# A change to a kernel

A Trainium2 kernel in Tile for eight cores. Each change is traced through the code before it is run; then its result is given, and at the end why.

## The inputs

From the reference program:

~~~python
kernel_name = 'mk_adaln_d1_jaxref_r4_b65933'
~~~

The reference program's inputs, by name, type and shape, before any split over the cores:

~~~text
L0_attn_x: bfloat16 [1, 2048, 512]
L0_attn_Wq: bfloat16 [512, 512]
L0_attn_Wk: bfloat16 [128, 512]
L0_attn_Wv: bfloat16 [128, 512]
L0_attn_Wo: bfloat16 [512, 512]
L0_ffn_router_w: bfloat16 [512, 64]
L0_ffn_router_bias: bfloat16 [64]
L0_ffn_wg: bfloat16 [64, 512, 128]
L0_ffn_wu: bfloat16 [64, 512, 128]
L0_ffn_wd: bfloat16 [64, 128, 512]
L0_ffn_swg: bfloat16 [2, 512, 512]
L0_ffn_swu: bfloat16 [2, 512, 512]
L0_ffn_swd: bfloat16 [2, 512, 512]
L0_c: bfloat16 [1, 512]
L0_wmod: bfloat16 [512, 3072]
~~~

## The kernel

This version passes the check below. Parts that the changes do not touch are left out, as marked.

~~~python
import contextlib
import numpy as np
import ml_dtypes
import concourse.bass as bass
import concourse.tile as tile
from concourse import mybir
from concourse.libnrt import PhysicalAddress, get_dma_mask_from_physical, logical_to_physical_core_id
BF = mybir.dt.bfloat16
F32 = mybir.dt.float32
F16 = mybir.dt.float16
I32 = mybir.dt.int32
ACT = mybir.ActivationFunctionType
OP = mybir.AluOpType
AX = mybir.AxisListType
NCORE = 8
NEG = -1.0e30
W = 16
X = 8
NX = 8 * X
XU = X
WX = 4
BIG = 1024.0
GROUPS = [list(range(8))]
def input_shard_spec():
    return {}
# ... lines 26 to 47 left out
        for qt in range(2):
# ... lines 49 to 66 left out
    half = np.broadcast_to(np.concatenate([iw, ix])[None], (128, 1024 + NX * WX)).astype(np.float16)
# ... lines 68 to 74 left out
def kernel(tc, ins, outs):
# ... lines 76 to 87 left out
    NT = (128 - W) // WX
# ... lines 89 to 94 left out
    ):
        att_scope = tc.sbuf_pool(name="att", bufs=1)
        att = att_scope.__enter__()
        def psA(name, dt=F32):
            n = 1024 if dt == F32 else 2048
            return ps.tile([128, n], dt, tag="A", bufs=2, name=name)
        def psB(name, dt=F32):
            n = 512 if dt == F32 else 1024
            return ps.tile([128, n], dt, tag="B", bufs=4, name=name)
        nc.scalar.preload_act_table_set("natural_log_exp_and_others")
        wkr = att.tile([128, 2, 512], BF, name="wkr")
        wqr = att.tile([128, 4, 512], BF, tag="wqr", name="wqr")
        wm = [att.tile([128, 4, 512], BF, name="wm%d" % j) for j in range(6)]
        wmd = ins["L0_wmod"][:, :].rearrange("(p k) n -> p k n", k=4)
        def load_wm(j):
            nc.sync.dma_start(out=wm[j][:], in_=wmd[:, :, j * 512 : (j + 1) * 512])
        xt = wrk.tile([128, 5, 512], BF, tag="xt", name="xt")
        nc.vector.memset(xt[0:32, 4, :], 0.0)
        cT = wrk.tile([128, 4], BF, name="cT")
        nc.scalar.dma_start(out=cT[:], in_=ins["L0_c"][0, :].rearrange("(p k) -> p k", k=4))
        csh = cst.tile([128, 1313], BF, name="csh")
# ... lines 116 to 131 left out
        cco = cst.tile([128, 514 + NX], BF, name="cco")
# ... lines 133 to 138 left out
        wor = att.tile([128, 4, 512], BF, name="wor")
# ... lines 140 to 142 left out
        wd = wrk.tile([128, 8, 512], BF, name="wd")
        nc.sync.dma_start(out=wd[:], in_=ins["L0_ffn_wd"][bass.ds(mine, 8), :, :].rearrange("e f d -> f e d"))
        rwb = wrk.tile([128, 4, 64], BF, name="rwb")
        nc.sync.dma_start(out=rwb[:], in_=ins["L0_ffn_router_w"][:, :].rearrange("(p k) e -> p k e", k=4))
        rbias = cst.tile([128, 64], BF, name="rbias")
        nc.sync.dma_start(out=rbias[:], in_=ins["L0_ffn_router_bias"][None, :].to_broadcast([128, 64]))
        chf = cst.tile([128, 1024 + NX * WX], F16, name="chf")
# ... lines 150 to 152 left out
        ce = cst.tile([64, 64 + NX + NT + 1], F32, name="ce")
# ... lines 154 to 158 left out
        swg = wrk.tile([128, 2, 4, 512], BF, tag="swg", name="swg")
        nc.sync.dma_start(out=swg[:], in_=ins["L0_ffn_swg"][:, :, :].rearrange("s (p k) h -> p s k h", k=4))
        swu = wrk.tile([128, 2, 4, 512], BF, tag="swu", name="swu")
        nc.sync.dma_start(out=swu[:], in_=ins["L0_ffn_swu"][:, :, :].rearrange("s (p k) h -> p s k h", k=4))
        wgu = wrk.tile([128, 8, 2, 512], BF, name="wgu")
# ... lines 164 to 167 left out
        swd = wrk.tile([128, 8, 512], BF, name="swd")
# ... lines 169 to 179 left out
        mx = [att.tile([128, 128], BF, name="mx%d" % q) for q in range(2)]
        for qt in range(2):
            nc.gpsimd.memset(mx[qt][:], 0.0)
        zero = cst.tile([128, 512], BF, name="zero")
        nc.vector.memset(zero[:], 0.0)
        warm = psA("warm")
        def fill(ap, n):
            for _ in range(n):
                nc.tensor.matmul(ap, lhsT=zero[:, 0:128], rhs=zero[:, 0 : ap.shape[-1]], start=True, stop=True)
        fill(warm[:, 0:512], 13)
        eps = cst.tile([128, 1], F32, name="eps")
        nc.vector.memset(eps[:], 1e-5)
        cf = wrk.tile([128, 4], F32, name="cf")
        nc.vector.tensor_copy(cf[:], cT[:])
        ex = wrk.tile([128, 4], F32, name="ex")
        nc.scalar.activation(ex[:], cf[:], ACT.Exp, scale=-1.0)
        nc.vector.tensor_scalar(out=ex[:], in0=ex[:], scalar1=1.0, scalar2=None, op0=OP.add)
        rc = wrk.tile([128, 4], F32, name="rc")
        nc.vector.reciprocal(rc[:], ex[:])
        sc = wrk.tile([128, 4], F32, name="sc")
        nc.vector.tensor_tensor(out=sc[:], in0=cf[:], in1=rc[:], op=OP.mult)
        shl = wrk.tile([128, 4, 2], BF, name="shl")
        nc.vector.tensor_copy(shl[:, :, 0], sc[:])
        nc.vector.tensor_tensor(out=shl[:, :, 1], in0=sc[:], in1=shl[:, :, 0], op=OP.subtract)
        def mod_mm(pm, n, j, strided):
            for ch in range(4):
                cols = slice(ch, 512, 4) if strided else slice(ch * 128, ch * 128 + 128)
                for k in range(4):
                    nc.tensor.matmul(
                        pm[:, 8 * n + 2 * ch : 8 * n + 2 * ch + 2],
                        lhsT=wm[j][:, k, cols],
                        rhs=shl[:, k, :],
                        start=(k == 0),
                        stop=(k == 3),
                    )
        def mod_sum(pm, n, name):
            r = wrk.tile([128, 4 * n], F32, name=name)
            nc.vector.tensor_reduce(
                out=r[:], in_=pm[:, 0 : 8 * n].rearrange("p (c t) -> p c t", t=2), axis=AX.X, op=OP.add
            )
            return r
        mv1 = wrk.tile([128, 5, 2], F32, name="mv1")
        rs1 = wrk.tile([128, 5], F32, name="rs1")
        xn = att.tile([128, 5, 512], BF, name="xn")
        def ln1_stats(t):
            st = rot.tile([128, 6], F32, name="st1", bufs=4)
            n = 32 if t == 4 else 128
            nc.vector.bn_stats(st[0:n], xt[0:n, t, :])
            nc.vector.bn_aggr(mv1[0:n, t, :], st[0:n])
        def ln1_rstd(a, b):
            lnv = rot.tile([128, 5], F32, name="lnv")
            n = 32 if a == 4 else 128
            nc.scalar.activation(lnv[0:n, a:b], mv1[0:n, a:b, 1], ACT.Ln, bias=eps[0:n])
            nc.scalar.activation(rs1[0:n, a:b], lnv[0:n, a:b], ACT.Exp, scale=-0.5)
        nb1 = wrk.tile([128, 5], F32, name="nb1")
        def ln1_norm_act(t):
            nc.vector.tensor_scalar(
                out=nb1[:, t : t + 1], in0=mv1[:, t, 0:1], scalar1=rs1[:, t : t + 1], scalar2=-1.0, op0=OP.mult, op1=OP.mult
            )
            nc.scalar.activation(xn[:, t, :], xt[:, t, :], ACT.Identity, scale=rs1[:, t : t + 1], bias=nb1[:, t : t + 1])
        def ln1_norm(t, eng):
            n = 32 if t == 4 else 128
            eng.tensor_scalar(
                out=xn[0:n, t, :], in0=xt[0:n, t, :], scalar1=mv1[0:n, t, 0:1], scalar2=rs1[0:n, t : t + 1],
                op0=OP.subtract, op1=OP.mult,
            )
        wqT = att.tile([128, 4, 512], BF, name="wqT")
        hT = att.tile([128, 4, 544], BF, name="hT")
        wkT = att.tile([128, 4, 2, 128], BF, name="wkT")
        def wk_transpose():
            pt = psA("pt_wk", BF)
            for hh in range(2):
                for c in range(4):
                    nc.tensor.transpose(pt[:, hh * 1024 + c * 128 : hh * 1024 + (c + 1) * 128], wkr[:, hh, c:512:4], ident)
            nc.scalar.activation(
                wkT[:].rearrange("p c h n -> p h c n"),
                pt[:].rearrange("p (h n) -> p h n", h=2)[:, :, 0:512].rearrange("p h (c n) -> p h c n", c=4),
                ACT.Copy,
            )
        ph = [psB("pt_h", BF) for c in range(4)]
        def h_transpose(t):
            n = 32 if t == 4 else 128
            for c in range(4):
                nc.tensor.transpose(ph[c][:, t * 128 : t * 128 + n], xn[0:n, t, c:512:4], ident[0:n, 0:n])
# ... lines 264 to 280 left out
        ln1_norm(4, nc.vector)
        pm1 = psA("pm1")
        mod_mm(pm1, 0, 0, True)
        mod_mm(pm1, 1, 1, True)
# ... lines 285 to 287 left out
        h_transpose(4)
        pwq = psA("pt_wq", BF)
        for c in range(4):
            for t in range(4):
                nc.tensor.transpose(pwq[:, c * 512 + t * 128 : c * 512 + (t + 1) * 128], wqr[:, t, c:512:4], ident)
        def wqT_copy(c):
            wo_ = wqT[:, c, :].rearrange("p (g v d) -> p g v d", g=4, v=4)
            wi_ = pwq[:, c * 512 : (c + 1) * 512].rearrange("p (v g d) -> p g v d", g=4, v=4)
            if c < 2:
                nc.scalar.activation(wo_, wi_, ACT.Copy)
            else:
                nc.vector.tensor_copy(wo_, wi_)
        ca = wrk.tile([128, 4], F32, name="ca")
        nc.vector.tensor_scalar(out=ca[:], in0=m1[:, 4:8], scalar1=1.0, scalar2=None, op0=OP.add)
        for c in range(4):
            if c % 2 == 0:
                nc.vector.tensor_scalar(
                    out=hT[:, c, :], in0=ph[c][:, 0:544], scalar1=ca[:, c : c + 1], scalar2=m1[:, c : c + 1], op0=OP.mult, op1=OP.add
                )
            else:
                nc.scalar.activation(hT[:, c, :], ph[c][:, 0:544], ACT.Identity, scale=ca[:, c : c + 1], bias=m1[:, c : c + 1])
        for c in (0, 2, 1, 3):
            wqT_copy(c)
        kT = att.tile([128, 544], BF, name="kT")
        pk = psA("pk")
        fill(pk[:, 0:512], 1)
        for n0, n1 in ((0, 512), (512, 544)):
            for c in range(4):
                nc.tensor.matmul(pk[:, n0:n1], lhsT=wkT[:, c, 0, :], rhs=hT[:, c, n0:n1], start=(c == 0), stop=(c == 3))
        k0 = wrk.tile([128, 1], F32, name="k0")
        nc.vector.tensor_tensor(out=k0[:], in0=pk[:, 512:513], in1=cco[:, 513:514], op=OP.mult)
        nc.scalar.activation(kT[:, 256:512], pk[:, 256:512], ACT.Copy)
        keep = wrk.tile([128, 1], F32, name="keep")
        nc.gpsimd.tensor_copy(keep[:], cco[:, 512:513])
        for n0, n1 in ((0, 256), (512, 544)):
            nc.vector.tensor_scalar(out=kT[:, n0:n1], in0=pk[:, n0:n1], scalar1=keep[:], scalar2=k0[:], op0=OP.mult, op1=OP.add)
        qT = att.tile([128, 4, 256], BF, name="qT")
        for g2 in range(2):
# ... lines 326 to 337 left out
            if g2 == 0:
                nc.vector.tensor_scalar(out=qo, in0=pq[:], scalar1=float(1.0 / np.sqrt(32.0)), scalar2=None, op0=OP.mult)
            else:
                nc.scalar.activation(qo, pq[:], ACT.Copy, scale=float(1.0 / np.sqrt(32.0)))
        R = [att.tile([128, 512], BF, name="R%d" % q) for q in range(2)]
        pT = [att.tile([128, 3, 4, 512], BF, name="pT%d" % q) for q in range(2)]
        pTs = [att.tile([128, 512], BF, name="pTs%d" % q) for q in range(2)]
        x1 = wrk.tile([128, 2, 512], F32, name="x1")
        def max_unit(qt, u, fill=True):
            k2, g = u // 4, u % 4
            pA = psA("pS")
            base = qt * 128
            def s_mm(c0, c1, k0, start, stop):
                for kk in range(2):
                    r = slice(32 * (2 * k2 + kk), 32 * (2 * k2 + kk) + 32)
                    nc.tensor.matmul(
                        pA[:, kk * 512 + c0 : kk * 512 + c1],
                        lhsT=qT[r, g, base : base + 128],
                        rhs=kT[r, k0 : k0 + c1 - c0],
                        start=start,
                        stop=stop,
                    )
            if fill:
                for kk in range(2):
                    for _ in range(2):
                        nc.tensor.matmul(pA[:, kk * 512 + 388 : kk * 512 + 512], lhsT=zero[:, 0:128], rhs=zero[:, 0:124], start=True, stop=True)
            for kk in range(2):
                nc.tensor.matmul(pA[:, kk * 512 : kk * 512 + 256], lhsT=ident, rhs=mtri, start=True, stop=False)
            s_mm(0, 128, base + 256, False, False)
            s_mm(128, 256, base, False, True)
            s_mm(256, 384, base + 128, True, True)
            s_mm(384, 388, 512, True, True)
            c = 64 * k2 + g
            nc.vector.tensor_reduce(
                out=mx[qt][:, c : c + 33 : 32],
                in_=pA[:].rearrange("p (a b) -> p a b", a=2)[:, :, 0:388],
                axis=AX.X,
                op=OP.max,
                negate=True,
            )
        def max_end(qt, k2):
            pt = psB("pt_m", BF)
            r = slice(64 * k2, 64 * k2 + 64)
            nc.tensor.transpose(pt[r, 0:128], mx[qt][:, r], ident)
            nc.vector.scalar_tensor_tensor(
                out=R[qt][r, :].rearrange("p (g q) -> p g q", g=4),
                in0=pt[r, None, 0:128].to_broadcast([64, 4, 128]),
                scalar=csh[r, 1056:1057],
                in1=delta[r, :].rearrange("p (g q) -> p g q", g=4),
                op0=OP.add,
                op1=OP.mult,
            )
        def exp_unit(qt, u, wide):
            k2, kb = u // 3, u % 3
            key = (qt + kb) * 128
            var = 1 if qt + kb < 2 else 0
            if wide:
                pA = psA("pST")
                os = [pA[:, 0:512], pA[:, 512:1024]]
            else:
                os = [psB("pSTa")[:], psB("pSTb")[:]]
            for kk in range(2):
                r = slice(32 * (2 * k2 + kk), 32 * (2 * k2 + kk) + 32)
                nc.tensor.matmul(os[kk], lhsT=kT[r, key : key + 128], rhs=qT[r, :, qt * 128 : (qt + 1) * 128], start=True, stop=False)
            for kk in range(2):
                r = slice(32 * (2 * k2 + kk), 32 * (2 * k2 + kk) + 32)
                nc.tensor.matmul(os[kk], lhsT=onesL[r, var, :], rhs=R[qt][r, :], start=False, stop=True)
            if wide:
                nc.scalar.activation(pT[qt][:, kb, 2 * k2 : 2 * k2 + 2, :].rearrange("p a b -> p (a b)"), pA[:], ACT.Exp)
            else:
                for kk in range(2):
                    nc.scalar.activation(pT[qt][:, kb, 2 * k2 + kk, :], os[kk], ACT.Exp)
            if kb != 1:
                sg_ = 1 if kb == 0 else -1
                po = pT[qt][:, kb, 2 * k2 : 2 * k2 + 2, :].rearrange("p a (g q) -> p (a g) q", g=4)
                nc.gpsimd.affine_select(
                    out=po, in_=po, pattern=[[0, 8], [-sg_, 128]], compare_op=OP.is_ge, fill=0.0, base=-1 if kb == 0 else 0,
                    channel_multiplier=sg_,
                )
        def sink_unit(qt):
            pB = psB("pSs")
            for kv in range(4):
                r = slice(32 * kv, 32 * kv + 32)
                nc.tensor.matmul(
                    pB[r, :], lhsT=kT[r, 512:544], rhs=qT[r, :, qt * 128 : (qt + 1) * 128], start=True, stop=False
                )
            for kv in range(4):
                r = slice(32 * kv, 32 * kv + 32)
                nc.tensor.matmul(pB[r, :], lhsT=onesL[r, 0, 0:32], rhs=R[qt][r, :], start=False, stop=False)
            for kv in range(4):
                r = slice(32 * kv, 32 * kv + 32)
                nc.tensor.matmul(
                    pB[r, :], lhsT=ident[r, r], rhs=msink[r, qt, None, :].to_broadcast([32, 4, 128]), start=False, stop=True
                )
            nc.scalar.activation(pTs[qt][:], pB[:], ACT.Exp)
        YZ = {}
        def yz_alloc(qt):
            YZ[qt] = (psB("pY"), psB("pZ"))
        def yz_unit(qt, kb, first, last):
            pY, pZ = YZ[qt]
            for kv in range(4):
                r = slice(32 * kv, 32 * kv + 32)
                if kb < 3:
                    nc.tensor.matmul(pZ[r, :], lhsT=ones32, rhs=pT[qt][:, kb, kv, :], start=first, stop=last)
                else:
                    nc.tensor.matmul(pZ[r, :], lhsT=ones32[r, :], rhs=pTs[qt][r, :], start=first, stop=last)
            for kv in range(4):
                r = slice(32 * kv, 32 * kv + 32)
                if kb < 3:
                    nc.tensor.matmul(pY[r, :], lhsT=V[:, qt + kb, r], rhs=pT[qt][:, kb, kv, :], start=first, stop=last)
                else:
                    nc.tensor.matmul(pY[r, :], lhsT=V[r, 4, 0:32], rhs=pTs[qt][r, :], start=first, stop=last)
        def att_out(qt):
            pY, pZ = YZ[qt]
            lz = rot.tile([128, 512], F32, name="lz", bufs=1)
            nc.scalar.activation(lz[:], pZ[:], ACT.Ln)
            rec = rot.tile([128, 512], F32, name="rec", bufs=1)
            nc.scalar.activation(rec[:], lz[:], ACT.Exp, scale=-1.0)
            yT = rot.tile([128, 4, 128], BF, name="yT")
            nc.vector.tensor_tensor(out=yT[:].rearrange("p g q -> p (g q)"), in0=pY[:], in1=rec[:], op=OP.mult)
            return yT
        def wo_transpose(g):
            pt = psB("pt_wo", BF)
            for t in range(4):
                nc.tensor.transpose(pt[:, t * 128 : (t + 1) * 128], wop[:, t, g, :], ident)
            nc.scalar.activation(woT[:, g, :], pt[:, 0:512], ACT.Copy)
        def mod_part(pm, n, j, strided, chs):
            for ch in chs:
                cols = slice(ch, 512, 4) if strided else slice(ch * 128, ch * 128 + 128)
                for k in range(4):
                    nc.tensor.matmul(
                        pm[:, 8 * n + 2 * ch : 8 * n + 2 * ch + 2],
                        lhsT=wm[j][:, k, cols],
                        rhs=shl[:, k, :],
                        start=(k == 0),
                        stop=(k == 3),
                    )
        max_unit(0, 0)
        pm2 = psB("pm2")
        mod_part(pm2, 0, 2, False, (0, 1))
        max_unit(0, 1)
        V = att.tile([128, 5, 128], BF, name="V")
        pv = psB("pv")
        for t in range(4):
            for c in range(4):
                nc.tensor.matmul(
                    pv[:, t * 128 : (t + 1) * 128], lhsT=hT[:, c, t * 128 : (t + 1) * 128], rhs=wkT[:, c, 1, :], start=(c == 0), stop=(c == 3)
                )
        nc.scalar.activation(V[:, 0:4, :].rearrange("p t n -> p (t n)"), pv[:], ACT.Copy)
        mod_part(pm2, 0, 2, False, (2, 3))
        m2 = mod_sum(pm2, 1, "m2")
        sgn = wrk.tile([128, 4], F32, name="sgn")
        nc.gpsimd.tensor_scalar(out=sgn[:], in0=m2[:], scalar1=0.0, scalar2=-0.5, op0=OP.is_ge, op1=OP.add)
        ab = wrk.tile([128, 4], F32, name="ab")
        nc.gpsimd.tensor_tensor(out=ab[:], in0=m2[:], in1=sgn[:], op=OP.mult)
        nc.gpsimd.tensor_scalar(out=ab[:], in0=ab[:], scalar1=0.125, scalar2=4.0, op0=OP.max, op1=OP.mult)
        gab = wrk.tile([128, 4], F32, name="gab")
        nc.gpsimd.tensor_tensor(out=gab[:], in0=ab[:], in1=sgn[:], op=OP.mult)
        pv4 = psB("pv4")
        for c in range(4):
            for kv in range(4):
                r = slice(32 * kv, 32 * kv + 32)
                nc.tensor.matmul(pv4[r, 0:32], lhsT=hT[:, c, 512:544], rhs=wkT[:, c, 1, r], start=(c == 0), stop=(c == 3))
        nc.scalar.activation(V[:, 4, 0:32], pv4[:, 0:32], ACT.Copy)
        woT = wrk.tile([128, 4, 512], BF, tag="woT", name="woT")
        wop = att.tile([128, 4, 4, 128], BF, tag="wqr", name="wop")
        for t in range(4):
            nc.scalar.activation(
                wop[:, t, :, :].rearrange("p g (v d) -> p g v d", v=4),
                wor[:, t, :].rearrange("p (v g d) -> p g v d", v=4, g=4),
                ACT.Copy,
                scale=gab[:, t : t + 1],
            )
        elh = wrk.tile([64, 1], F16, name="elh")
        nc.gpsimd.tensor_copy(elh[:], elc)
        one64 = wrk.tile([64, 1], F16, name="one64")
        nc.gpsimd.memset(one64[:], 1.0)
        identf = cst.tile([128, 128], F32, name="identf")
        nc.gpsimd.tensor_copy(identf[:], ident)
        rwf = wrk.tile([128, 4, 64], F32, name="rwf")
        nc.gpsimd.tensor_copy(rwf[:], rwb[:])
        max_unit(0, 2)
        max_unit(0, 3)
        pgb = psB("pgb")
        def gb_mm(k):
            for i in range(2):
                nc.tensor.matmul(
                    pgb[:], lhsT=shl[:, k, i : i + 1].to_broadcast([128, 128]), rhs=wm[5][:, k, :],
                    start=(k == 0 and i == 0), stop=(k == 3 and i == 1),
                )
        max_unit(0, 4)
        gb_mm(0)
        max_end(0, 0)
        max_unit(0, 5, False)
        exp_unit(0, 0, False)
        gb_mm(1)
        max_unit(0, 6, False)
        exp_unit(0, 1, False)
        gb_mm(2)
        max_unit(0, 7, False)
        gb_mm(3)
        gb = wrk.tile([128, 512], F32, name="gb")
        gbs = rot.tile([128, 512], F32, tag="rec", bufs=1, name="gbs")
        nc.vector.tensor_scalar(out=gbs[:], in0=pgb[:], scalar1=0.0, scalar2=-0.5, op0=OP.is_ge, op1=OP.add)
        nc.vector.tensor_tensor(out=gb[:], in0=pgb[:], in1=gbs[:], op=OP.mult)
        exp_unit(0, 2, False)
        max_unit(1, 0)
        max_end(0, 1)
        nc.vector.scalar_tensor_tensor(out=gb[:], in0=gb[:], scalar=0.125, in1=gbs[:], op0=OP.max, op1=OP.mult)
        nc.gpsimd.tensor_scalar(out=gb[:], in0=gb[:], scalar1=4.0, scalar2=None, op0=OP.mult)
        pm3 = psB("pm3")
        mod_part(pm3, 0, 3, True, (0, 1))
        max_unit(1, 1)
        exp_unit(0, 3, False)
        mod_part(pm3, 0, 3, True, (2, 3))
        max_unit(1, 2)
        exp_unit(0, 4, False)
        mod_part(pm3, 1, 4, True, (0, 1))
        max_unit(1, 3)
        exp_unit(0, 5, False)
        mod_part(pm3, 1, 4, True, (2, 3))
        m3 = mod_sum(pm3, 2, "m3")
        sb_ = m3[:, 0:4]
        cb_ = wrk.tile([128, 4], F32, name="cb_")
        nc.vector.tensor_scalar(out=cb_[:], in0=m3[:, 4:8], scalar1=1.0, scalar2=None, op0=OP.add)
        sbh = wrk.tile([128, 4, 2], BF, name="sbh")
        nc.vector.tensor_copy(sbh[:, :, 0], sb_)
        nc.vector.tensor_tensor(out=sbh[:, :, 1], in0=sb_, in1=sbh[:, :, 0], op=OP.subtract)
        rwm = wrk.tile([128, 4, 64], F32, name="rwm")
        for k in range(4):
            nc.gpsimd.tensor_scalar(out=rwm[:, k, :], in0=rwf[:, k, :], scalar1=cb_[:, k : k + 1], scalar2=None, op0=OP.mult)
        sink_unit(0)
        max_unit(1, 4)
        max_end(1, 0)
        for g in range(4):
            wo_transpose(g)
        max_unit(1, 5)
        exp_unit(1, 0, False)
        yz_alloc(0)
        yz_unit(0, 0, True, False)
        max_unit(1, 6, False)
        exp_unit(1, 1, False)
        yz_unit(0, 1, False, False)
        yz_unit(0, 2, False, False)
        max_unit(1, 7, False)
        exp_unit(1, 2, False)
        yz_unit(0, 3, False, True)
        max_end(1, 1)
        psbw = psB("psbw")
        for k in range(4):
            for i in range(2):
                nc.tensor.matmul(
                    psbw[:, 0:64], lhsT=sbh[:, k, i : i + 1].to_broadcast([128, 128]), rhs=rwb[:, k, :],
                    start=(k == 0 and i == 0), stop=(k == 3 and i == 1),
                )
        sbw = wrk.tile([128, 64], F32, name="sbw")
        nc.vector.tensor_copy(sbw[:], psbw[:, 0:64])
        def wd_scale(i, eng):
            eng.tensor_tensor(out=wd[:, i, :], in0=wd[:, i, :], in1=gb[:], op=OP.mult)
        mv2 = wrk.tile([128, 2, 2], F32, name="mv2")
        xn2 = wrk.tile([128, 2, 512], F32, tag="xn2", name="xn2")
        xn2b = wrk.tile([128, 2, 512], BF, name="xn2b")
        h2f = wrk.tile([128, 2, 512], F32, tag="h2f", name="h2f")
        h2b = wrk.tile([128, 4, 256], BF, name="h2b")
        lg = wrk.tile([128, 2, 64], F32, name="lg")
        t8 = wrk.tile([128, 2, 8], F32, name="t8")
        sel = wrk.tile([128, 2, 64], BF, name="sel")
        comb = wrk.tile([128, 2, 64], BF, name="comb")
        rk = wrk.tile([128, 2, 64], F16, name="rk")
        O = wrk.tile([128, 2, 1024], BF, tag="O", name="O")
        rkTb = wrk.tile([64, 2, 128], F32, name="rkTb")
        cnt = wrk.tile([64, 2], BF, name="cnt")
        cnta = wrk.tile([64, 8, 2], BF, name="cnta")
        def wo_x1(qt, yT):
            pO = psB("pO")
            for g in range(4):
                nc.tensor.matmul(pO[:], lhsT=yT[:, g, :], rhs=woT[:, g, :], start=(g == 0), stop=(g == 3))
            nc.vector.tensor_tensor(out=x1[:, qt, :], in0=pO[:], in1=xt[:, 2 + qt, :], op=OP.add)
        rss = {}
        def ln2_a(h):
            st = rot.tile([128, 6], F32, name="st2")
            nc.vector.bn_stats(st[:], x1[:, h, :])
            nc.vector.bn_aggr(mv2[:, h, :], st[:])
            lnv = rot.tile([128, 1], F32, name="lnv2")
            nc.scalar.activation(lnv[:], mv2[:, h, 1:2], ACT.Ln, bias=eps[:])
            rs = rot.tile([128, 1], F32, name="rs2")
            nc.scalar.activation(rs[:], lnv[:], ACT.Exp, scale=-0.5)
            rss[h] = rs
        def ln2_b(h):
            nc.vector.tensor_scalar(
                out=xn2[:, h, :], in0=x1[:, h, :], scalar1=mv2[:, h, 0:1], scalar2=rss[h][:], op0=OP.subtract, op1=OP.mult
            )
            (nc.gpsimd if h == 0 else nc.vector).tensor_copy(xn2b[:, h, :], xn2[:, h, :])
        def h2_transpose(h):
            pt = psB("pt_h2")
            for c in range(4):
                nc.tensor.transpose(pt[:, c * 128 : (c + 1) * 128], xn2[:, h, c:512:4], identf[:])
            nc.scalar.activation(h2f[:, h, 0:256], pt[:, 0:256], ACT.Copy)
            nc.vector.tensor_copy(h2f[:, h, 256:512], pt[:, 256:512])
            for c in range(4):
                nc.gpsimd.tensor_scalar(
                    out=h2b[:, c, h * 128 : (h + 1) * 128], in0=h2f[:, h, c * 128 : (c + 1) * 128],
                    scalar1=cb_[:, c : c + 1], scalar2=sb_[:, c : c + 1], op0=OP.mult, op1=OP.add,
                )
        nms = {}
        def router_a(h):
            pl = psB("pl")
            for c in range(4):
                nc.tensor.matmul(pl[:, 0:64], lhsT=h2f[:, h, c * 128 : (c + 1) * 128], rhs=rwm[:, c, :], start=(c == 0), stop=(c == 3))
            nc.vector.tensor_tensor(out=lg[:, h, :], in0=pl[:, 0:64], in1=sbw[:], op=OP.add)
            lb = rot.tile([128, 64], F32, name="lb")
            nc.vector.tensor_tensor(out=lb[:], in0=lg[:, h, :], in1=rbias[:], op=OP.add)
            nc.vector.max(t8[:, h, :], lb[:])
            nm = rot.tile([128, 1], F32, name="nm")
            nms[h] = nm
            nc.vector.tensor_scalar(out=sel[:, h, :], in0=lb[:], scalar1=t8[:, h, 3:4], scalar2=None, op0=OP.is_ge)
            nc.vector.tensor_reduce(out=nm[:], in_=lg[:, h, :], axis=AX.X, op=OP.max, negate=True)
        def router_b(h):
            prk = psB("prk")
            nc.tensor.matmul(prk[:, 0:64], lhsT=upper, rhs=sel[:, h, :], start=True, stop=True)
            nc.tensor.matmul(prk[0:64, 64:192], lhsT=sel[:, h, :], rhs=upper, start=True, stop=True)
            nc.tensor.matmul(prk[0:64, 192:193], lhsT=sel[:, h, :], rhs=ones32[:, 0:1], start=True, stop=True)
            nc.vector.tensor_copy(rk[:, h, :], prk[:, 0:64])
            nc.vector.tensor_tensor(
                out=O[:, h, :].rearrange("p (w e) -> p w e", w=W),
                in0=rk[:, h, None, :].to_broadcast([128, W, 64]),
                in1=iota_w.rearrange("p (w e) -> p w e", w=W),
                op=OP.is_equal,
            )
            nc.vector.tensor_copy(rkTb[:, h, :], prk[0:64, 64:192])
            nc.vector.tensor_copy(cnt[:, h : h + 1], prk[0:64, 192:193])
        def weights(h):
            nm = nms[h]
            ee = rot.tile([128, 64], F32, name="ee")
            nc.scalar.activation(ee[:], lg[:, h, :], ACT.Exp, bias=nm[:])
            ew = rot.tile([128, 64], F32, name="ew")
            ss = rot.tile([128, 1], F32, name="ss")
            nc.vector.scalar_tensor_tensor(
                out=ew[:], in0=ee[:], scalar=1.0, in1=sel[:, h, :], op0=OP.mult, op1=OP.mult, accum_out=ss[:]
            )
            rr = rot.tile([128, 1], F32, name="rr")
            nc.vector.reciprocal(rr[:], ss[:])
            nc.vector.tensor_scalar(out=comb[:, h, :], in0=ew[:], scalar1=rr[:], scalar2=None, op0=OP.mult)
        exp_unit(1, 3, True)
        for i in range(5):
            wd_scale(i, nc.vector)
        yT0 = att_out(0)
        exp_unit(1, 4, True)
        exp_unit(1, 5, True)
        sink_unit(1)
        wo_x1(0, yT0)
        yz_alloc(1)
        yz_unit(1, 0, True, False)
        yz_unit(1, 1, False, False)
        yz_unit(1, 3, False, False)
        yz_unit(1, 2, False, True)
        ln2_a(0)
        ln2_b(0)
        yT1 = att_out(1)
        h2_transpose(0)
        att_scope.__exit__(None, None, None)
        moe = scopes.enter_context(tc.sbuf_pool(name="moe", bufs=1, reuse_waits="tile"))
        XR = [moe.tile([128, 8, 2, 4, W * 4], BF, name="XR%d" % i) for i in range(2)]
        XRx = moe.tile([128, 8, 2, 4, WX * X], BF, name="XRx")
        XS = [moe.tile([128, 8, 2, 4, W * 4], BF, tag="XS%d" % i, name="XS%d" % i) for i in range(2)]
        XSx = moe.tile([128, 8, 2, 4, WX * X], BF, tag="XSx", name="XSx")
        YR = [moe.tile([128, 8, 512], BF, name="YR%d" % i) for i in range(2)]
        YRx = moe.tile([128, X // 2, 512], BF, name="YRx")
        out_scope = tc.collective(
# ... lines 707 to 709 left out
        def xchg(slot, dst, src, **kw):
            inc = cc.remote_dma_broadcast_einops(dst, src, remote_sem=cc.sems[slot], **kw)
            cc.wait_inc(cc.sems[slot], inc, acquire=[dst])
        asT = wrk.tile([128, 8, 256], BF, name="asT")
        sh0 = [psA("psh0"), psA("psh1")]
        def shared0_mm(s, jj):
            for t, wt in enumerate((swg, swu)):
                for ch in range(4):
                    nc.tensor.matmul(
                        sh0[s][:, t * 512 + jj * 128 : t * 512 + (jj + 1) * 128], lhsT=wt[:, s, ch, jj * 128 : (jj + 1) * 128],
                        rhs=h2b[:, ch, 0:128], start=(ch == 0), stop=(ch == 3),
                    )
        def shared0_act(s):
            sg = rot.tile([128, 512], BF, tag="sgs0", name="sgs0", bufs=1)
            nc.scalar.activation(sg[:], sh0[s][:, 0:512], ACT.Silu)
            nc.vector.tensor_tensor(
                out=asT[:, 4 * s : 4 * s + 4, 0:128], in0=sh0[s][:, 512:1024].rearrange("p (j n) -> p j n", j=4),
                in1=sg[:].rearrange("p (j n) -> p j n", j=4), op=OP.mult,
            )
        def shared_up(h, j):
# ... lines 730 to 740 left out
            sg = rot.tile([128, 128], BF, name="sgs", bufs=3)
            nc.scalar.activation(sg[:], pg[:, 0:128], ACT.Silu)
            nc.vector.tensor_tensor(out=asT[:, j, t], in0=pg[:, 128:256], in1=sg[:], op=OP.mult)
        def evac_mod(dst, src, ch, act):
            if act:
                nc.scalar.activation(dst, src, ACT.Identity, scale=cb_[:, ch : ch + 1], bias=sb_[:, ch : ch + 1])
            else:
                nc.vector.tensor_scalar(
                    out=dst, in0=src, scalar1=cb_[:, ch : ch + 1], scalar2=sb_[:, ch : ch + 1], op0=OP.mult, op1=OP.add
                )
        def dispatch(half, h):
            Ov = O[:, h, :].rearrange("p (w c e) -> p w c e", w=W, c=8)[:, :, :, 4 * half : 4 * half + 4]
            for ch in range(4):
                pd = psB("pd")
                nc.tensor.matmul(pd[:], lhsT=xn2b[:, h, ch:512:4], rhs=Ov, start=True, stop=True)
                evac_mod(
                    XS[half][:, :, h, ch, :].rearrange("p c (w e) -> p w c e", w=W),
                    pd[:].rearrange("p (w c e) -> p w c e", w=W, c=8),
                    ch,
                    ch < 3 if h == 0 else ch % 2 == 0,
                )
        def send(half, h):
            xchg(
                2 * h + half,
                XR[half][:, :, h].rearrange("p r c n -> p r (c n)"),
                XS[half][:, :, h].rearrange("p r c n -> p r (c n)"),
                rearrange="R p S f -> S p R f",
            )
        wo_x1(1, yT1)
        ln2_a(1)
        router_a(0)
        ln2_b(1)
        router_b(0)
        shared0_mm(0, 0)
        shared0_mm(0, 1)
        h2_transpose(1)
        router_a(1)
        dispatch(0, 0)
        send(0, 0)
        for i in range(5, 8):
            wd_scale(i, nc.gpsimd)
        dispatch(1, 0)
        router_b(1)
        send(1, 0)
        xchg(4, cnta[:], cnt[:], repeat="R p f -> S p R f")
        shared0_mm(0, 2)
        shared0_mm(0, 3)
        dispatch(0, 1)
        send(0, 1)
        dispatch(1, 1)
        send(1, 1)
        weights(0)
        weights(1)
        nc.scalar.preload_act_table_set("silu_and_others")
        for jj in range(4):
            shared0_mm(1, jj)
        PT = moe.tile([128, 2, 8, 128], BF, name="PT")
        PTx = moe.tile([128, 2, X // 2, 128], BF, name="PTx")
        Ow = moe.tile([128, 2, 8, 128], BF, name="Ow")
        OwX = moe.tile([128, 2, X // 2, 128], BF, name="OwX")
        nc.gpsimd.memset(OwX[:], 0.0)
        def spread(h):
            nc.gpsimd.tensor_tensor(
                out=Ow[:, h, :, :].rearrange("p e (c w) -> p w c e", c=8),
                in0=O[:, h, :].rearrange("p (w c e) -> p w c e", w=W, c=8),
                in1=comb[:, h, None, :].to_broadcast([128, W, 64]).rearrange("p w (c e) -> p w c e", c=8),
                op=OP.mult,
            )
# ... lines 809 to 814 left out
        def expert_up(u):
            if u < 8:
                half, e4, e = u // 4, u % 4, u
                xv = XR[half][:].rearrange("p r h c (w e) -> p c e (r h) w", e=4)
                pg = psB("pge")
                for ch in range(4):
# ... lines 821 to 823 left out
                sg = rot.tile([128, 256], BF, name="sge", bufs=3)
                nc.scalar.activation(sg[:], pg[:, 0:256], ACT.Silu)
                ae = rot.tile([128, 2, 8 * W], BF, name="ae", bufs=3)
# ... lines 827 to 833 left out
            else:
# ... lines 835 to 844 left out
                sg = rot.tile([128, 2 * n], BF, name="sgx", bufs=3)
                nc.scalar.activation(sg[:], pg[:, 0 : 2 * n], ACT.Silu)
                ax = rot.tile([128, 2 * n], BF, name="ax", bufs=3)
                nc.vector.tensor_tensor(out=ax[:], in0=pg[:, 2 * n : 4 * n], in1=sg[:], op=OP.mult)
                acts[u] = (ax, None)
        mxc = wrk.tile([64, 1], F32, name="mxc")
        nc.vector.tensor_reduce(out=mxc[:], in_=cnta[:].rearrange("p r h -> p (r h)"), axis=AX.X, op=OP.max)
        gj = wrk.tile([64, NT], F32, name="gj")
        ge = wrk.tile([64, 1], F32, name="ge")
        nc.vector.tensor_scalar(out=gj[:], in0=thr, scalar1=mxc[:], scalar2=0.0, op0=OP.is_lt, op1=OP.add, accum_out=ge[:])
        combT = wrk.tile([64, 256], F16, name="combT")
# ... lines 856 to 859 left out
        x0 = wrk.tile([64, 3], F32, name="x0")
# ... lines 861 to 865 left out
        ovf = wrk.tile([64, 1], F16, name="ovf")
        nc.vector.tensor_scalar(out=ovf[:], in0=x0[:, 1:2], scalar1=float(XU), scalar2=None, op0=OP.is_gt)
        Sa = wrk.tile([64, NX], F32, name="Sa")
        nc.vector.tensor_scalar(out=Sa[:], in0=xc, scalar1=x0[:, 0:1], scalar2=None, op0=OP.is_ge)
        S = wrk.tile([64, NX], F16, name="S")
        nc.vector.scalar_tensor_tensor(out=S[:], in0=xc, scalar=x0[:, 1:2], in1=Sa[:], op0=OP.is_lt, op1=OP.mult)
        rkT = wrk.tile([64, 256], F16, name="rkT")
# ... lines 873 to 875 left out
        Ox = wrk.tile([128, 2, NX * WX], BF, name="Ox")
        R2 = wrk.tile([128, 2, NX], F16, name="R2")
        Wx = wrk.tile([128, 2, NX], BF, name="Wx")
        elw = wrk.tile([1, NX], F32, name="elw")
        elp = wrk.tile([1, 1], F32, name="elp")
        eli = wrk.tile([1, 1], I32, name="eli")
# ... lines 882 to 889 left out
        for h in range(2):
            nc.vector.tensor_tensor(
                out=Ox[:, h, :].rearrange("p (w n) -> p w n", w=WX),
                in0=R2[:, h, None, :].to_broadcast([128, WX, NX]),
                in1=iota_x.rearrange("p (w n) -> p w n", w=WX),
                op=OP.is_equal,
# ... lines 896 to 901 left out
        flg = wrk.tile([1, 1], I32, name="flg")
# ... lines 903 to 906 left out
        for h in range(2):
            for ch in range(4):
                pd = psB("pdx")
                nc.tensor.matmul(pd[:, 0 : NX * WX], lhsT=xn2b[:, h, ch:512:4], rhs=Ox[:, h, :], start=True, stop=True)
                evac_mod(
                    XSx[:, :, h, ch, :].rearrange("p c (w e) -> p w c e", w=WX),
# ... lines 913 to 918 left out
        fw = wrk.tile([128, 2048], BF, tag="woT", name="fw")
        fF = wrk.tile([128, 2, 512], F32, tag="xn2", name="fF")
        left = wrk.tile([64, 256], BF, name="left")
        fcl = wrk.tile([128, 2, 64], F32, name="fcl")
        with tc.If(flag > 0):
# ... lines 924 to 934 left out
            with tc.For_i(0, 64, 1) as ie:
# ... lines 936 to 947 left out
                sg = rot.tile([128, 512], BF, tag="sgs0", bufs=1, name="sgf")
                nc.scalar.activation(sg[:, 0:256], pg[:, 0:256], ACT.Silu)
                af = rot.tile([128, 2, 8 * W], BF, name="af", bufs=1)
# ... lines 951 to 957 left out
            for h in range(2):
                nc.vector.tensor_tensor(out=fF[:, h, :], in0=fF[:, h, :], in1=gb[:], op=OP.mult)
                nc.vector.tensor_tensor(out=x1[:, h, :], in0=x1[:, h, :], in1=fF[:, h, :], op=OP.add)
        spread(1)
        out_scope.__exit__(None, None, None)
        for h in range(2):
            for q in range(2):
                ov = OwX[:, h, :, :].rearrange("p x (q c t w) -> p q w c x t", q=2, c=8, t=2)[:, q, :, :, :, h]
                nc.gpsimd.tensor_tensor(
                    out=ov,
                    in0=Ox[:, h, :].rearrange("p (w c x q) -> p q w c x", w=WX, c=8, q=2)[:, q],
                    in1=Wx[:, h, None, :].to_broadcast([128, WX, NX]).rearrange("p w (c x q) -> p q w c x", c=8, q=2)[:, q],
                    op=OP.mult,
                )
        gw = [wrk.tile([128, 2, 1024], BF, tag=t, name="gw_" + t) for t in ("woT", "xn2", "h2f", "O")]
        gd = [wrk.tile([128, 5, 512], BF, tag="xt", name="gd0"), moe.tile([128, 4, 512], BF, tag="XSx", name="gd1")]
        wordv = nc.vector.value_load(eli[0:1, 0:1], min_val=0, max_val=8**X - 1)
        wordp = nc.gpsimd.value_load(eli[0:1, 0:1], min_val=0, max_val=8**X - 1)
        def granule_weights(xx):
            ev = (wordv >> (3 * xx)) & 7
            nc.vector.tensor_copy(gw[xx // 2][:, xx % 2, :], wgu[:, bass.ds(ev, 1), :, :].rearrange("p o t n -> p (o t n)"))
        for xx in range(X):
            ep = (wordp >> (3 * xx)) & 7
            if xx >= X - 3:
                nc.gpsimd.tensor_copy(gw[xx // 2][:, xx % 2, :], wgu[:, bass.ds(ep, 1), :, :].rearrange("p o t n -> p (o t n)"))
            nc.gpsimd.tensor_copy(gd[xx // 4][:, xx % 4, :], wd[:, bass.ds(ep, 1), :].rearrange("p o n -> p (o n)"))
        def pt_b(h):
            pt = psB("pt_o", BF)
            for e in range(8):
                nc.tensor.transpose(pt[:, e * 128 : (e + 1) * 128], Ow[:, h, e, :], ident)
            nc.scalar.activation(PT[:, h, :, :].rearrange("p e t -> p (e t)"), pt[:], ACT.Copy)
        def pt_c(h):
            ptx = psB("pt_ox", BF)
            for xx in range(X // 2):
                nc.tensor.transpose(ptx[:, xx * 128 : (xx + 1) * 128], OwX[:, h, xx, :], ident)
            nc.scalar.activation(PTx[:, h, :, :].rearrange("p e t -> p (e t)"), ptx[:, 0 : X // 2 * 128], ACT.Copy)
        fina = [
            wrk.tile([128, 2, 8, 256], BF, tag="swg", name="fina0"),
            wrk.tile([128, 2, 8, 256], BF, tag="swu", name="fina1"),
# ... lines 997 to 1002 left out
        YS = [moe.tile([128, 8, 512], BF, tag="XS%d" % i, name="YS%d" % i) for i in range(2)]
        YSx = moe.tile([64, 2, X // 2, 512], BF, name="YSx")
# ... lines 1005 to 1021 left out
        xs = wrk.tile([128, 2, 512], F32, name="xs")
        pshd = {}
        def shared_down_a(h):
            pO = pshd[h] = psB("pshd")
            for j in range(8):
                nc.tensor.matmul(pO[:], lhsT=asT[:, j, h * 128 : (h + 1) * 128], rhs=swd[:, j, :], start=(j == 0), stop=(j == 7))
        def shared_down_b(h):
            pO = pshd[h]
            tmp = rot.tile([128, 512], F32, name="shtmp", bufs=1)
            nc.vector.tensor_tensor(out=tmp[:], in0=pO[:], in1=gb[:], op=OP.mult)
            nc.vector.tensor_tensor(out=xs[:, h, :], in0=tmp[:], in1=x1[:, h, :], op=OP.add)
        back = "R (S w) x d -> S (R w) x d"
        NU = 8 + X // 2
# ... lines 1035 to 1061 left out
        fin = wrk.tile([128, 2, 512], BF, name="fin")
# ... lines 1063 to 1092 left out
~~~

## The check

Each version is built for the chip and then run in the instruction-level simulator with its race detector on. The run must end, and the outputs must be finite and agree with the reference within bounds. A version can fail by a data race, a semaphore race, a deadlock, NaN or inf, wrong values, a read of memory that it has not written, or a refusal by the build. The simulator fills memory that was never written with NaN and refuses most reads of bytes that still belong to an earlier tile. Tile gives a tile its slot at its first write; tiles of one tag take their slots in the order in which the code first writes them, while other ready work may be reordered; a deadlock over slots is found when the kernel is built. The race detector takes semaphore waits and drains, with what follows from them, as order. Queue order serves between TensorE's matmuls and transposes, except in the row-tile case below; on another engine it does not order a compute instruction's write after an earlier compute instruction's read, whatever the distance. It also counts as data races, when nothing orders them, two engines on one PSUM bank and 32-partition quadrant, reads included; two matmuls from different row tiles of one tiling mode into one bank and quadrant; and two Pool instructions in which different Q7 cores both read or both write the same 16 partitions, the cores being counted from each operand's start partition. A wait on an engine's compute instruction covers its earlier compute instructions. Most reads of SBUF or PSUM bytes last written under another tensor's name are refused, padding included.

## Change 1, to the kernel above

~~~diff
--- before.py
+++ after.py
@@ -375,8 +375,8 @@
                 op=OP.max,
                 negate=True,
             )
-        def max_end(qt, k2):
-            pt = psB("pt_m", BF)
+        def max_end(qt, k2, wide=False):
+            pt = (psA if wide else psB)("pt_m", BF)
             r = slice(64 * k2, 64 * k2 + 64)
             nc.tensor.transpose(pt[r, 0:128], mx[qt][:, r], ident)
             nc.vector.scalar_tensor_tensor(
@@ -447,20 +447,26 @@
                     nc.tensor.matmul(pY[r, :], lhsT=V[:, qt + kb, r], rhs=pT[qt][:, kb, kv, :], start=first, stop=last)
                 else:
                     nc.tensor.matmul(pY[r, :], lhsT=V[r, 4, 0:32], rhs=pTs[qt][r, :], start=first, stop=last)
-        def att_out(qt):
+        def att_rec(qt):
             pY, pZ = YZ[qt]
             lz = rot.tile([128, 512], F32, name="lz", bufs=1)
             nc.scalar.activation(lz[:], pZ[:], ACT.Ln)
             rec = rot.tile([128, 512], F32, name="rec", bufs=1)
             nc.scalar.activation(rec[:], lz[:], ACT.Exp, scale=-1.0)
+            return rec
+        def att_y(qt, rec):
+            pY, pZ = YZ[qt]
             yT = rot.tile([128, 4, 128], BF, name="yT")
             nc.vector.tensor_tensor(out=yT[:].rearrange("p g q -> p (g q)"), in0=pY[:], in1=rec[:], op=OP.mult)
             return yT
-        def wo_transpose(g):
+        def wo_transpose(g, dve=False):
             pt = psB("pt_wo", BF)
             for t in range(4):
                 nc.tensor.transpose(pt[:, t * 128 : (t + 1) * 128], wop[:, t, g, :], ident)
-            nc.scalar.activation(woT[:, g, :], pt[:, 0:512], ACT.Copy)
+            if dve:
+                nc.vector.tensor_copy(woT[:, g, :], pt[:, 0:512])
+            else:
+                nc.scalar.activation(woT[:, g, :], pt[:, 0:512], ACT.Copy)
         def mod_part(pm, n, j, strided, chs):
             for ch in chs:
                 cols = slice(ch, 512, 4) if strided else slice(ch * 128, ch * 128 + 128)
@@ -566,32 +572,26 @@
         rwm = wrk.tile([128, 4, 64], F32, name="rwm")
         for k in range(4):
             nc.gpsimd.tensor_scalar(out=rwm[:, k, :], in0=rwf[:, k, :], scalar1=cb_[:, k : k + 1], scalar2=None, op0=OP.mult)
+        max_unit(1, 4)
         sink_unit(0)
-        max_unit(1, 4)
         max_end(1, 0)
-        for g in range(4):
-            wo_transpose(g)
+        wo_transpose(0)
+        wo_transpose(1)
         max_unit(1, 5)
         exp_unit(1, 0, False)
         yz_alloc(0)
         yz_unit(0, 0, True, False)
         max_unit(1, 6, False)
-        exp_unit(1, 1, False)
+        exp_unit(1, 1, True)
         yz_unit(0, 1, False, False)
+        wo_transpose(2, True)
         yz_unit(0, 2, False, False)
         max_unit(1, 7, False)
-        exp_unit(1, 2, False)
+        exp_unit(1, 2, True)
+        wo_transpose(3, True)
         yz_unit(0, 3, False, True)
-        max_end(1, 1)
-        psbw = psB("psbw")
-        for k in range(4):
-            for i in range(2):
-                nc.tensor.matmul(
-                    psbw[:, 0:64], lhsT=sbh[:, k, i : i + 1].to_broadcast([128, 128]), rhs=rwb[:, k, :],
-                    start=(k == 0 and i == 0), stop=(k == 3 and i == 1),
-                )
-        sbw = wrk.tile([128, 64], F32, name="sbw")
-        nc.vector.tensor_copy(sbw[:], psbw[:, 0:64])
+        rec0 = att_rec(0)
+        max_end(1, 1, True)
         def wd_scale(i, eng):
             eng.tensor_tensor(out=wd[:, i, :], in0=wd[:, i, :], in1=gb[:], op=OP.mult)
         mv2 = wrk.tile([128, 2, 2], F32, name="mv2")
@@ -620,14 +620,15 @@
             nc.vector.bn_aggr(mv2[:, h, :], st[:])
             lnv = rot.tile([128, 1], F32, name="lnv2")
             nc.scalar.activation(lnv[:], mv2[:, h, 1:2], ACT.Ln, bias=eps[:])
-            rs = rot.tile([128, 1], F32, name="rs2")
+            rs = rss[h] = rot.tile([128, 1], F32, name="rs2")
             nc.scalar.activation(rs[:], lnv[:], ACT.Exp, scale=-0.5)
-            rss[h] = rs
         def ln2_b(h):
+            rs = rss[h]
             nc.vector.tensor_scalar(
-                out=xn2[:, h, :], in0=x1[:, h, :], scalar1=mv2[:, h, 0:1], scalar2=rss[h][:], op0=OP.subtract, op1=OP.mult
-            )
-            (nc.gpsimd if h == 0 else nc.vector).tensor_copy(xn2b[:, h, :], xn2[:, h, :])
+                out=xn2[:, h, :], in0=x1[:, h, :], scalar1=mv2[:, h, 0:1], scalar2=rs[:], op0=OP.subtract, op1=OP.mult
+            )
+        def ln2_c(h, eng):
+            eng.tensor_copy(xn2b[:, h, :], xn2[:, h, :])
         def h2_transpose(h):
             pt = psB("pt_h2")
             for c in range(4):
@@ -666,10 +667,12 @@
             )
             nc.vector.tensor_copy(rkTb[:, h, :], prk[0:64, 64:192])
             nc.vector.tensor_copy(cnt[:, h : h + 1], prk[0:64, 192:193])
-        def weights(h):
-            nm = nms[h]
-            ee = rot.tile([128, 64], F32, name="ee")
-            nc.scalar.activation(ee[:], lg[:, h, :], ACT.Exp, bias=nm[:])
+        ees = {}
+        def weights_a(h):
+            ee = ees[h] = rot.tile([128, 64], F32, name="ee")
+            nc.scalar.activation(ee[:], lg[:, h, :], ACT.Exp, bias=nms[h][:])
+        def weights_b(h):
+            ee = ees[h]
             ew = rot.tile([128, 64], F32, name="ew")
             ss = rot.tile([128, 1], F32, name="ss")
             nc.vector.scalar_tensor_tensor(
@@ -679,22 +682,34 @@
             nc.vector.reciprocal(rr[:], ss[:])
             nc.vector.tensor_scalar(out=comb[:, h, :], in0=ew[:], scalar1=rr[:], scalar2=None, op0=OP.mult)
         exp_unit(1, 3, True)
-        for i in range(5):
-            wd_scale(i, nc.vector)
-        yT0 = att_out(0)
+        exp_unit(1, 5, True)
+        yT0 = att_y(0, rec0)
+        wd_scale(0, nc.vector)
+        wo_x1(0, yT0)
         exp_unit(1, 4, True)
-        exp_unit(1, 5, True)
+        ln2_a(0)
         sink_unit(1)
-        wo_x1(0, yT0)
+        psbw = psB("psbw")
+        for k in range(4):
+            for i in range(2):
+                nc.tensor.matmul(
+                    psbw[:, 0:64], lhsT=sbh[:, k, i : i + 1].to_broadcast([128, 128]), rhs=rwb[:, k, :],
+                    start=(k == 0 and i == 0), stop=(k == 3 and i == 1),
+                )
+        sbw = wrk.tile([128, 64], F32, name="sbw")
+        nc.vector.tensor_copy(sbw[:], psbw[:, 0:64])
+        ln2_b(0)
+        ln2_c(0, nc.gpsimd)
         yz_alloc(1)
         yz_unit(1, 0, True, False)
+        yz_unit(1, 2, False, False)
+        h2_transpose(0)
+        for i in range(1, 4):
+            wd_scale(i, nc.vector)
         yz_unit(1, 1, False, False)
-        yz_unit(1, 3, False, False)
-        yz_unit(1, 2, False, True)
-        ln2_a(0)
-        ln2_b(0)
-        yT1 = att_out(1)
-        h2_transpose(0)
+        yz_unit(1, 3, False, True)
+        rec1 = att_rec(1)
+        yT1 = att_y(1, rec1)
         att_scope.__exit__(None, None, None)
         moe = scopes.enter_context(tc.sbuf_pool(name="moe", bufs=1, reuse_waits="tile"))
         XR = [moe.tile([128, 8, 2, 4, W * 4], BF, name="XR%d" % i) for i in range(2)]
@@ -748,16 +763,16 @@
                 nc.vector.tensor_scalar(
                     out=dst, in0=src, scalar1=cb_[:, ch : ch + 1], scalar2=sb_[:, ch : ch + 1], op0=OP.mult, op1=OP.add
                 )
-        def dispatch(half, h):
+        def dispatch(half, h, acts_, chs=range(4)):
             Ov = O[:, h, :].rearrange("p (w c e) -> p w c e", w=W, c=8)[:, :, :, 4 * half : 4 * half + 4]
-            for ch in range(4):
+            for ch in chs:
                 pd = psB("pd")
                 nc.tensor.matmul(pd[:], lhsT=xn2b[:, h, ch:512:4], rhs=Ov, start=True, stop=True)
                 evac_mod(
                     XS[half][:, :, h, ch, :].rearrange("p c (w e) -> p w c e", w=W),
                     pd[:].rearrange("p (w c e) -> p w c e", w=W, c=8),
                     ch,
-                    ch < 3 if h == 0 else ch % 2 == 0,
+                    ch in acts_,
                 )
         def send(half, h):
             xchg(
@@ -766,32 +781,36 @@
                 XS[half][:, :, h].rearrange("p r c n -> p r (c n)"),
                 rearrange="R p S f -> S p R f",
             )
+        router_a(0)
         wo_x1(1, yT1)
         ln2_a(1)
-        router_a(0)
+        router_b(0)
         ln2_b(1)
-        router_b(0)
         shared0_mm(0, 0)
-        shared0_mm(0, 1)
+        dispatch(0, 0, (0, 1), (0, 1))
         h2_transpose(1)
+        dispatch(0, 0, (3,), (2, 3))
+        send(0, 0)
         router_a(1)
-        dispatch(0, 0)
-        send(0, 0)
-        for i in range(5, 8):
-            wd_scale(i, nc.gpsimd)
-        dispatch(1, 0)
+        ln2_c(1, nc.vector)
+        dispatch(1, 0, (0, 1, 2))
         router_b(1)
         send(1, 0)
         xchg(4, cnta[:], cnt[:], repeat="R p f -> S p R f")
+        weights_a(0)
+        weights_a(1)
+        shared0_mm(0, 1)
+        dispatch(0, 1, (0, 2))
+        send(0, 1)
+        dispatch(1, 1, (0, 2))
+        send(1, 1)
+        weights_b(0)
+        weights_b(1)
+        nc.scalar.preload_act_table_set("silu_and_others")
+        for i in range(4, 8):
+            wd_scale(i, nc.gpsimd)
         shared0_mm(0, 2)
         shared0_mm(0, 3)
-        dispatch(0, 1)
-        send(0, 1)
-        dispatch(1, 1)
-        send(1, 1)
-        weights(0)
-        weights(1)
-        nc.scalar.preload_act_table_set("silu_and_others")
         for jj in range(4):
             shared0_mm(1, jj)
         PT = moe.tile([128, 2, 8, 128], BF, name="PT")
~~~

### Trace

1. Hunks in order.
- `max_end`: `wide` picks tag A instead of B for `pt_m` (bf16).
- `att_out` is split into `att_rec` (lz, rec, each `bufs=1`) and `att_y` (pY, rec, yT).
- `wo_transpose`: optional VectorE evacuation into `woT`.
- Main order: `max_unit(1,4)` goes before `sink_unit(0)`; the wo transposes are spread out; `exp_unit(1,1)` and `(1,2)` become wide; `att_rec(0)` comes early; psbw/sbw move later.
- `ln2_a/b/c`: the bf16 copy is split off; `rss` is stored earlier.
- `weights` is split into `weights_a` (ee) and `weights_b`.
- Tail of attention: exp order 3,5,4; yz order 0,2,1,3; `h2_transpose(0)` between yz units.
- `dispatch` takes an engine set and a channel list; the MoE front end is reordered; `wd_scale` is split 0 / 1–3 / 4–7.

2. Does the wide `pt_m` fit tag A? `psA` with BF gives 2048 × 2 = 4096 bytes, the same two banks as 1024 fp32. The transpose writes `pt[64:128, 0:128]`, and `scalar_tensor_tensor` reads exactly `pt[r, None, 0:128]`. Only bytes written under that name are read. PSUM enters VectorE as one tensor; `delta` and the `csh` scalar are as before.

3. Tag A liveness, 2 slots, in program order: max(1,4), max(1,5), max(1,6), exp(1,1), max(1,7), exp(1,2), pt_m, exp(1,3), exp(1,5), exp(1,4), psh0, psh1. Each of the first ten is finished by its own evacuation before the next is first written. psh0 opens in `shared0_mm(0,0)` and psh1 in the final `shared0_mm(1, jj)` loop. That makes two live at most, after every attention tile has been consumed. No cycle arises here.

4. Tag B liveness, 4 slots. pSs, pt_m, pt_wo0 and pt_wo1 each close at once; pSTa/pSTb close in `exp_unit(1,0,False)`. Then pZ0 and pY0 stay open. pt_wo2 and pt_wo3 come and go: three live. `att_rec(0)` ends pZ0 and `att_y(0)` ends pY0, which precedes pO of `wo_x1(0, yT0)`. pSs and psbw follow and close. Then pZ1 and pY1 open, and pt_h2 of `h2_transpose(0)` makes three. Its readers, `nc.scalar.activation(h2f...)` and `nc.vector.tensor_copy(h2f...)`, do not depend on yz(1,1). From `router_a(0)` onward pl, pO, prk, pd and pt_h2 are each evacuated within their helper. The maximum is three of four, so program order is a workable schedule.

5. Rot slots. Could ee1 block ee0? Now `weights_a(0)`, `weights_a(1)`, `weights_b(0)` hold two `ee` tiles, and `rot`'s default count is in unprinted lines. The earlier order already held two `nm` tiles: `router_a(1)` wrote the second before `weights(0)` read the first, both with the default count. The default is therefore likely at least 2. `rec`: gbs (tag "rec") is last read in the `gb` update well before; rec0 is read by `att_y(0)` before `att_rec(1)`; lz likewise. rs2 and yT never hold more than two.

6. Producers before readers in attention. `exp_unit(1,1,True)` and `(1,2,True)` have k2=0 and need `R[1][0:64]`, written by `max_end(1,0)` earlier. Units 3, 5 and 4 need `R[1][64:128]`, written by `max_end(1,1,True)` above them. yz(1,0) uses exp 0 and 3; yz(1,2) uses 2 and 5; yz(1,1) uses 1 and 4; yz(1,3) uses `sink_unit(1)`. All come earlier. `first` sits on kb=0 and `last` on kb=3, the first and last issued.

7. Accumulation bits. Does pt_h2 between yz units clear pY's bits? It is a separate tile, and two live tiles never share a bank; the Trainium skill's PSUM page confines a `first_mm` clear to one bank and the written quadrants. Within yz, kv selects separate quadrants.

8. Row tiles. Wide exp with k2=0 puts kk=0 (rows 0–31) in the first bank and kk=1 (rows 32–63) in the second; both matmuls of one bank use the same `r`. A slot just used by `max_unit(1,7)` on rows 64–127 is released only after its `tensor_reduce`, which itself waits for those matmuls. The order goes through a semaphore, so nothing overlaps.

9. LayerNorm and router. `ln2_b(0)` uses `rss[0]`, set in `ln2_a(0)`; `ln2_c(0, nc.gpsimd)` writes `xn2b[0]` before `dispatch(·,0)`. `ln2_c(1, nc.vector)` precedes `dispatch(0,1,...)`. `sbw` is written before `router_a(0)`, which also finds `h2f[0]` and `rwm` written. `wo_x1(0)` follows all four `woT` copies. `weights_a(h)` reads `lg` and `nms[h]` from both routers, already run.

10. Dispatch. `dispatch(0,0,(0,1),(0,1))` covers channels 0 and 1; the second call covers 2 (VectorE) and 3 (ScalarE); then `send(0,0)`. All four channels of `XS[0]` for h=0 are written before the send. The other three calls use `range(4)`. Slots run 0, 1, 4, 2, 3 as before, with `cnt` filled by both `router_b` calls first. The same text runs on every core.

11. Expert scaling: 0, then `range(1, 4)`, then `range(4, 8)` on Pool: each index once, ahead of the `gd` copies. The Pool operands start at partition 0 and span 128, so each Q7 core keeps its own 16 partitions, and all are SBUF.

12. Scope exit. Every printed use of `att` tiles (pT, pTs, V, wop, kT, qT, R) precedes `att_scope.__exit__`; afterwards `wo_x1(1)` reads woT, xt and yT from other pools. psbw uses `sbh` and `rwb` from wrk. The collective's opening lines are left out, but the sends stay inside it.

13. Activation tables. Both Exp calls of `weights_a` and the Ln/Exp of `ln2_a(1)` are coded before the silu preload; `weights_b` is VectorE only. New operands: `nc.vector.tensor_copy(woT..., pt[:, 0:512])` reads bf16 PSUM and writes SBUF, which the skill's PSUM page allows for reads of any dtype. No tag's largest tile grows, so space is unchanged.

14. Weighing: no step leaves a fault. The riskiest new access is `ee` held twice, closed by the two `nm` tiles already kept in `rot`; next is `h2_transpose(0)` inside the open yz group, closed by the count of three B slots out of four. The forecast is that the version passes.

Verdict before the run: it passes the check (chance of passing: 88 in 100).

### Result

The version passed the check.

## Why change 1 passed

A near version was refused by the build:

~~~text
ValueError: I-910 (InstTensorCopy): ins[0], tensor 'pt_wo_905', is in PSUM, which the Pool engine (nc.gpsimd) cannot read or write, and the compiler refuses it. Issue this instruction on nc.vector or nc.scalar, or give it a tensor in SBUF
~~~

From that version to this one:

~~~diff
--- before.py
+++ after.py
@@ -460,10 +460,10 @@
             nc.vector.tensor_tensor(out=yT[:].rearrange("p g q -> p (g q)"), in0=pY[:], in1=rec[:], op=OP.mult)
             return yT
-        def wo_transpose(g, pool=False):
+        def wo_transpose(g, dve=False):
             pt = psB("pt_wo", BF)
             for t in range(4):
                 nc.tensor.transpose(pt[:, t * 128 : (t + 1) * 128], wop[:, t, g, :], ident)
-            if pool:
-                nc.gpsimd.tensor_copy(woT[:, g, :], pt[:, 0:512])
+            if dve:
+                nc.vector.tensor_copy(woT[:, g, :], pt[:, 0:512])
             else:
                 nc.scalar.activation(woT[:, g, :], pt[:, 0:512], ACT.Copy)
@@ -583,12 +583,12 @@
         yz_unit(0, 0, True, False)
         max_unit(1, 6, False)
-        exp_unit(1, 1, False)
+        exp_unit(1, 1, True)
         yz_unit(0, 1, False, False)
+        wo_transpose(2, True)
         yz_unit(0, 2, False, False)
         max_unit(1, 7, False)
         exp_unit(1, 2, True)
+        wo_transpose(3, True)
         yz_unit(0, 3, False, True)
-        wo_transpose(2, True)
-        wo_transpose(3, True)
         rec0 = att_rec(0)
         max_end(1, 1, True)
~~~

The line that decides between the two versions is where the change moves two `woT` evacuations off ScalarE. `wo_transpose(2, True)` and `wo_transpose(3, True)` must read `pt`, which is a PSUM tile from `psB("pt_wo", BF)`, so the engine chosen decides legality. The passing text uses `nc.vector.tensor_copy(woT[:, g, :], pt[:, 0:512])`. The Trainium skill's PSUM page lets VectorE read PSUM in any dtype at element alignment, so a bf16 read of columns that the four transposes have just written is legal, and the write goes to SBUF.

The near version had `nc.gpsimd.tensor_copy(woT[:, g, :], pt[:, 0:512])` there. Its message names `pt_wo_905` as an input in PSUM that the Pool engine "cannot read or write". The skill page states the same rule. The engine on that line is what the message blames; the other differing lines rename the flag, move the two calls and make `exp_unit(1, 1)` wide.

Those differences also hold. While `pZ` and `pY` of query tile 0 are open, `pt_wo` is the third live tile among four B slots. `exp_unit(1, 1, True)` and `exp_unit(1, 2, True)` take tag A, so they add none to B. All four `woT` parts are coded before `wo_x1(0, yT0)` reads them.

The trace in hindsight. The forecast was right. Step 13 decides it: it names the new copy, its engine and its bf16 PSUM source, and closes it on the skill's PSUM page, whose engine table also rules out the near version's Pool copy. Step 4 closes the slot count: `pY`, `pZ` and `pt_wo` make three of four. Step 5 rests on the unprinted default count of `rot`, and infers a likely minimum of two from printed uses, and step 12 notes that the opening lines of the collective are left out. The pass settles both for this check; no chip run is shown.

To carry over. When a change moves the evacuation of a PSUM tile to another engine, check that the new engine can reach PSUM at all: VectorE and ScalarE can read it, Pool cannot. Then count the live tiles of the tag at the call's new place.
